# A change to a kernel

A Trainium2 kernel in raw Bass. Each change is traced through the code before it is run; then its result is given, and at the end why.

## The inputs

The reference program's inputs, by name, type and shape:

~~~text
x: float32 [8, 256, 128]
ctx_1024: float32 [8, 256, 128]
g_xattn: float32 [2]
g_ffn: float32 [2]
L0_xattn_Wq: float32 [128, 128]
L0_xattn_bq: float32 [128]
L0_xattn_Wk: float32 [128, 128]
L0_xattn_bk: float32 [128]
L0_xattn_Wv: float32 [128, 128]
L0_xattn_bv: float32 [128]
L0_xattn_Wo: float32 [128, 128]
L0_xattn_bo: float32 [128]
L0_ffn_integration_weight: float32 [128]
L0_ffn_mu: float32 [128]
L0_ffn_router_w1: float32 [128, 32]
L0_ffn_router_b1: float32 [32]
L0_ffn_router_w2: float32 [32, 8]
L0_ffn_router_b2: float32 [8]
L0_ffn_halt_w1: float32 [128, 32]
L0_ffn_halt_b1: float32 [32]
L0_ffn_halt_w2: float32 [32, 1]
L0_ffn_halt_b2: float32 [1]
L0_ffn_expert_w1: float32 [8, 256, 64]
L0_ffn_expert_b1: float32 [8, 64]
L0_ffn_expert_w2: float32 [8, 64, 384]
L0_ffn_expert_b2: float32 [8, 384]
L0_ffn_shared_w1: float32 [256, 64]
L0_ffn_shared_b1: float32 [64]
L0_ffn_shared_w2: float32 [64, 384]
L0_ffn_shared_b2: float32 [384]
L0_ffn_shared_weight: float32 []
L0_ffn_refine_w1: float32 [128, 256]
L0_ffn_refine_b1: float32 [256]
L0_ffn_refine_w2: float32 [256, 128]
L0_ffn_refine_b2: float32 [128]
L1_ffn_Wr: float32 [128, 8]
L1_ffn_br: float32 [8]
L1_ffn_W1: float32 [8, 128, 512]
L1_ffn_b1: float32 [8, 512]
L1_ffn_W2: float32 [8, 128, 512]
L1_ffn_b2: float32 [8, 512]
L1_ffn_W3: float32 [8, 512, 128]
L1_ffn_b3: float32 [8, 128]
~~~

## The kernel

This version passes the check below. Parts that the changes do not touch are left out, as marked.

~~~python
from contextlib import ExitStack
import concourse.bass as bass
from concourse import mybir
F32 = mybir.dt.float32
F32R = mybir.dt.float32r
BF16 = mybir.dt.bfloat16
U32 = mybir.dt.uint32
U16 = mybir.dt.uint16
F8 = mybir.dt.float8e4
ALU = mybir.AluOpType
ACT = mybir.ActivationFunctionType
AX = mybir.AxisListType
B, S, D = 8, 256, 128
T = B * S
P = 128
NT = T // P
CH = 512
NC = T // CH
TC = CH // P
BC = CH // S
H, HD = 16, 8
PAIRS = H // 2
GROUPS = H // 4
ROWS = 6 * HD
EPS = 1e-5
E = 8
HID = 64
DT = 0.1
FF = 512
MT = FF // P
ONE_BF16 = 0x3F80
CAP = 40.0
class Chain:
    def __init__(self, engine, semaphore):
        self.engine, self.semaphore, self.n = engine, semaphore, 0
    def then(self, instruction):
        instruction.then_inc(self.semaphore, 1)
        self.n += 1
    def wait(self):
        self.engine.wait_ge(self.semaphore, self.n)
def flamingo(nc, a, out):
    ctx = ExitStack()
    with ctx:
        def sb(name, shape, dt=F32):
            return ctx.enter_context(nc.sbuf_tensor(name, shape, dt))
        def sem(name):
            return ctx.enter_context(nc.semaphore(name))
# ... lines 48 to 53 left out
        meanvar = sb("meanvar", [P, NT, 2])
        rstd = sb("rstd", [P, NT])
        minus_half = sb("minus_half", [P, NT])
# ... lines 57 to 65 left out
        eb2 = sb("eb2", [P, 3 * D])
        choice_rows = sb("choice_rows", [P, 6])
        eb2_rest = sb("eb2_rest", [P, 3 * D])
        eb2_parts = sb("eb2_parts", [P, 2, 3 * D], BF16)
        eb2_rows = sb("eb2_rows", [P, 2, 3 * D], BF16)
# ... lines 71 to 81 left out
        fw2 = sb("fw2", [P, 2, D])
        iw = sb("iw", [P, D])
        fb2 = sb("fb2", [P, D])
        stage_a = ctx.enter_context(ExitStack())
        def sa(name, shape, dt=F32):
            return stage_a.enter_context(nc.sbuf_tensor(name, shape, dt))
# ... lines 88 to 110 left out
        def parts_view(memory):
            return memory[:, 0:3 * CH].bitcast(BF16).rearrange("p (s r n) -> p s r n", s=2, r=3)
# ... lines 113 to 116 left out
        def sm(name, shape, dt=F32):
            return stage_b.enter_context(nc.sbuf_tensor(name, shape, dt))
# ... lines 119 to 146 left out
        def sc(name, shape, dt=F32):
            return stage_c.enter_context(nc.sbuf_tensor(name, shape, dt))
# ... lines 149 to 178 left out
        stacked = nc.dram_tensor("stacked", [2, D, 6, T], BF16).ap()
        bank = [ctx.enter_context(nc.psum_tensor(f"bank{i}", [P, CH], F32)) for i in range(8)]
# ... lines 181 to 187 left out
        stats_ready = sem("stats_ready")
        rstd_ready = sem("rstd_ready")
# ... lines 190 to 193 left out
        xT_psum = sem("xT_psum")
# ... lines 195 to 213 left out
        y_psum = sem("y_psum")
        x1_ready = sem("x1_ready")
        dve_step = sem("dve_step")
        pool_step = sem("pool_step")
        out_done = sem("out_done")
        weights_in = sem("weights_in")
        route_zero = sem("route_zero")
        eb2_ready = sem("eb2_ready")
        selectors_in = sem("selectors_in")
        router_psum = sem("router_psum")
# ... lines 224 to 276 left out
        added = sem("added")
        fb2_ready = sem("fb2_ready")
        N_CONSTS = 9
        N_WEIGHTS = 23
        block = ctx.enter_context(nc.Block())
        def chunk(c):
            return slice(c * CH, (c + 1) * CH)
        def gate_use(it, c):
            return (4 + 3 * it) * c + 4 * NC * it
        @block.sync
        def _(sp):
# ... lines 288 to 292 left out
            for c in range(1, NC):
                sp.dma_start(x[:, c * TC:(c + 1) * TC, :], xv[:, c * TC:(c + 1) * TC, :]).then_inc(x_in[c], 16)
            for dst, src in ((rw1, "rw1"), (rw2, "rw2"), (rb1, "rb1"), (ew1, "ew1"), (eb1, "eb1"), (ew2, "ew2"), (eb2, "eb2"),
                             (choice_rows, "choice_rows"), (sw1, "sw1"), (sb1, "sb1"), (sw2, "sw2"), (sb2, "sb2"), (hw2, "hw2"),
                             (mu, "mu"), (iota24, "iota24"), (fw1, "fw1"), (fb1, "fb1"), (fw2, "fw2")):
                sp.dma_start(dst[:], a[src]).then_inc(weights_in, 16)
            for dst, src in ((rb2, "rb2"), (hb2, "hb2"), (iw, "iw"), (fb2, "fb2")):
                sp.dma_start(dst[:], a[src].partition_broadcast(P)).then_inc(weights_in, 16)
            sp.dma_start(shared_w[:, 0:1], a["shared_w"].partition_broadcast(P)).then_inc(weights_in, 16)
            for c in range(NC):
                sp.wait_ge(parts_ready, c + 1)
                pc = parts_of[c]
                for s, r0, r1, lo in ((0, 0, 3, 0), (0, 3, 4, 2), (0, 4, 6, 1)):
                    sp.dma_start(stacked[s, :, r0:r1, chunk(c)], pc[:, s, lo:lo + r1 - r0, :]).then_inc(stacked_out[c], 16)
                for r0, r1, part in ((0, 3, 2), (3, 5, 1), (5, 6, 0)):
                    sp.dma_start(stacked[1, :, r0:r1, chunk(c)],
                                 pc[:, 1, part:part + 1, :].to_broadcast([P, r1 - r0, CH])).then_inc(stacked_out[c], 16)
                sp.wait_ge(stacked_out[c], 96)
                sp.wait_ge(ks_zero, c + 1)
                for h in range(2):
                    rows = slice(ROWS * h, ROWS * h + ROWS)
                    view = stacked.rearrange("s (p a d) r n -> s a (d r) p n", a=2, d=HD)
                    sp.dma_start(qs[rows, :, chunk(c)], view[0, h, :, :, chunk(c)]).then_inc(stacks_in[c], 16)
                    sp.dma_start(ks[rows, :, h, chunk(c)], view[1, h, :, :, chunk(c)]).then_inc(stacks_in[c], 16)
                    sp.dma_start(ks[96:102, :, h, chunk(c)].bitcast(U16), a["max_rows"][h].rearrange("r (p n) -> r p n", p=PAIRS)).then_inc(stacks_in[c], 16)
            sp.wait_ge(x1_ready, B)
            sp.dma_start(choice_sel.bitcast(U16), a["choice_sel"]).then_inc(selectors_in, 16)
            sp.dma_start(weight_sel, a["weight_sel"]).then_inc(selectors_in, 16)
            sp.wait_ge(gate_psum, gate_use(1, NC))
            sp.dma_start(ctxT2[:], a["ctxT"]).then_inc(ctx2_in, 16)
            cv = a["ctx"].rearrange("(t p) f -> p t f", p=P)
            for c in range(NC):
                sp.dma_start(ctxm[:, c * TC:(c + 1) * TC, :], cv[:, c * TC:(c + 1) * TC, :]).then_inc(ctx2_in, 16)
            for dst, src in ((wr, a["wr"]), (br, a["br"].partition_broadcast(P)), (b12, a["b12"]), (b3, a["b3"]), (iota8, a["iota8"])):
                sp.dma_start(dst[:], src).then_inc(small2_in, 16)
            for e in range(E):
                if e >= 2:
                    sp.wait_ge(down_psum, NC * (e - 1))
                    sp.wait_ge(w12_ready, e - 1)
                sp.dma_start(w12[:, e % 2, 0, :], a["w1"][e]).then_inc(w_in[e], 16)
                sp.dma_start(w12[:, e % 2, 1, :], a["w2"][e]).then_inc(w_in[e], 16)
                sp.dma_start(w3[:, e % 2, :, :], a["w3"][e]).then_inc(w_in[e], 16)
            ov = out.rearrange("(t p) f -> p t f", p=P)
            for c in range(NC):
                sp.wait_ge(added, NC * (E - 1) + c + 1)
                sp.dma_start(ov[:, c * TC:(c + 1) * TC, :], x[:, c * TC:(c + 1) * TC, :]).then_inc(out_done, 16)
            sp.wait_ge(out_done, 16 * NC)
        @block.gpsimd
        def _(pool):
            steps = Chain(pool, pool_step)
            nc.gpsimd.memset(minus_half[:], -0.5)
            steps.then(nc.gpsimd.memset(v_aug[:], 1.0))
            for c in range(NC):
                nc.gpsimd.memset(ks[:, :, :, chunk(c)].bitcast(F32), 0.0).then_inc(ks_zero, 1)
            def rstd_of(norm):
                for c in range(NC):
                    pool.wait_ge(stats_ready, NC * norm + c + 1)
                    r = rstd[:, c * TC:(c + 1) * TC]
                    steps.then(nc.gpsimd.tensor_scalar(r, meanvar[:, c * TC:(c + 1) * TC, 1], EPS, None, ALU.add))
                    steps.wait()
                    nc.gpsimd.tensor_tensor(r, r, minus_half[:, 0:TC], ALU.pow).then_inc(rstd_ready, 1)
            rstd_of(0)
            pool.wait_ge(bo_gated, 1)
            for c in range(NC):
                pool.wait_ge(xn_ready, c + 1)
                xc = x[:, c * TC:(c + 1) * TC, :]
                nc.gpsimd.tensor_tensor(xc, xc, bo[:].rearrange("p (o f) -> p o f", o=1).to_broadcast([P, TC, D]), ALU.add).then_inc(xb_ready, 1)
            for b in range(B):
                if b % BC == 0:
                    pool.wait_ge(v_ready, b // BC + 1)
                if b >= BC:
                    pool.wait_ge(pv_done, GROUPS * (b - BC + 1))
                nc.gpsimd.tensor_copy(v_aug[:, b % BC, :, :, 0:HD], v_all[:, 2 * b:2 * b + 2, :, :]).then_inc(v_aug_ready, 1)
            pool.wait_ge(weights_in, 16 * N_WEIGHTS)
            for i in range(3):
                part = eb2_parts[:, 0, :]
                steps.then(nc.gpsimd.tensor_copy(part, eb2[:]))
                steps.wait()
                for k in range(2):
                    rows = choice_rows[:, 3 * k + i:3 * k + i + 1]
                    if i == 0:
                        steps.then(nc.gpsimd.tensor_scalar(eb2_rows[:, k, :], part, rows, None, ALU.mult))
                    else:
                        steps.then(nc.gpsimd.tensor_scalar(eb2_parts[:, 1, :], part, rows, None, ALU.mult))
                        steps.wait()
                        steps.then(nc.gpsimd.tensor_tensor(eb2_rows[:, k, :], eb2_rows[:, k, :], eb2_parts[:, 1, :], ALU.add))
                    steps.wait()
                if i < 2:
                    steps.then(nc.gpsimd.tensor_tensor(eb2[:], eb2[:], part, ALU.subtract))
                    steps.wait()
            pool.sem_inc(eb2_ready, 1)
            for i in range(2):
                nc.gpsimd.tensor_tensor(fw2[:, i, :], fw2[:, i, :], iw[:], ALU.mult)
            nc.gpsimd.tensor_tensor(fb2[:], fb2[:], iw[:], ALU.mult).then_inc(fb2_ready, 1)
            rstd_of(1)
            pool.wait_ge(x1_ready, B)
            nc.gpsimd.memset(route, 0.0).then_inc(route_zero, 1)
            for c in range(NC):
                pool.wait_ge(xn_ready, NC + c + 1)
                pool.wait_ge(xT_psum, NC + c + 1)
                pool.wait_ge(fb2_ready, 1)
                xc = xn[:, c * TC:(c + 1) * TC, :]
                steps.then(nc.gpsimd.tensor_tensor(xc, xc, fb2[:].rearrange("p (o f) -> p o f", o=1).to_broadcast([P, TC, D]), ALU.add))
            pool.wait_ge(chosen_ready, 16)
            for it in range(2):
                for c in range(NC):
                    n = it * NC + c
                    for j in range(4):
                        e = 4 * n + j
                        pool.wait_ge(gelu_done, 5 * n + j + 1)
                        nc.gpsimd.tensor_tensor(hidden[:, 1, j, c, :], unmasked[:, e % 2, :], chosen[:, 1, j, c, :], ALU.mult).then_inc(masked_second, 1)
            rstd_of(2)
            def split_weights(e):
                pool.wait_ge(w_in[e], 48)
                if e >= 2:
                    pool.wait_ge(up_psum, NC * MT * (e - 1))
                steps.then(nc.gpsimd.tensor_copy(w12_hi[:, e % 2, :, :], w12[:, e % 2, :, :]))
                steps.wait()
                nc.gpsimd.tensor_tensor(w12_lo[:, e % 2, :, :], w12[:, e % 2, :, :], w12_hi[:, e % 2, :, :].bitcast(F32),
                                        ALU.subtract).then_inc(w12_ready, 1)
            pool.wait_ge(x2_ready, NC)
            split_weights(0)
            rstd_of(3)
            for c in range(NC):
                pool.wait_ge(xT_ready, 3 * NC + c + 1)
                pool.wait_ge(xT_hi_ready, c + 1)
                nc.gpsimd.tensor_tensor(xT_lo[:, chunk(c)], xT[:, chunk(c)], xT_hi[:, chunk(c)].bitcast(F32), ALU.subtract).then_inc(xT_lo_ready, 1)
            for e in range(1, E):
                split_weights(e)
        @block.scalar
        def _(act):
# ... lines 424 to 428 left out
            for c in range(NC):
                act.wait_ge(xT_psum, c + 1)
                nc.scalar.copy(xT[:, chunk(c)], bank[4 * (c % 2)][:]).then_inc(xT_ready, 1)
                act.wait_ge(qkv_psum, c + 1)
# ... lines 433 to 440 left out
            for b in range(B):
                for h in range(H):
# ... lines 443 to 447 left out
                    act.wait_ge(s2_ready, H * b + h + 1)
                    if h == 4 and b == 0:
                        act.wait_ge(stacked_out[2], 96)
                    if h % 4 == 0 and g >= 2:
                        act.wait_ge(pv_done, g - 1)
                    nc.scalar.activation(probs[:, g % 2, h % 4, :, :], s2[h % 2][:].rearrange("p (k q) -> p k q", k=2), ACT.Exp,
                                         scale=float(HD) ** -0.5).then_inc(exp_done, 1)
            act.wait_ge(weights_in, 16 * N_WEIGHTS)
            for c in range(NC):
                act.wait_ge(xT_psum, NC + c + 1)
                nc.scalar.copy(xT[:, chunk(c)], bank[c][:]).then_inc(xT_ready, 1)
                act.wait_ge(router_psum, c + 1)
# ... lines 460 to 474 left out
            def gelus(it, c):
                n = NC * it + c
                for j in range(4):
                    e = 4 * n + j
                    act.wait_ge(hidden_psum, 5 * n + j + 1)
                    if e >= 2:
                        act.wait_ge(masked_first, e - 1)
                        act.wait_ge(masked_second, e - 1)
                    nc.scalar.activation(unmasked[:, e % 2, :], bank[(5 * n + j) % 2][:], ACT.Gelu, bias=eb1[:, j:j + 1]).then_inc(gelu_done, 1)
                act.wait_ge(hidden_psum, 5 * n + 5)
                nc.scalar.activation(shared_h[:, c, :], bank[(5 * n + 4) % 2][0:96, :], ACT.Gelu, bias=sb1[:, 0:1]).then_inc(gelu_done, 1)
            def softplus(it, c):
                for k in range(3):
                    u = 3 * (NC * it + c) + k
                    act.wait_ge(capped_ready, u + 1)
                    t = soft[:, k, c % 2, :]
                    steps.then(nc.scalar.activation(t, t, ACT.Exp))
                    steps.wait()
                    nc.scalar.activation(t, t, ACT.Ln, bias=1.0).then_inc(ln_done, 1)
            def sigmoids(it, c):
                n = NC * it + c
                if n:
                    act.wait_ge(state_ready, n)
                outs = [(halt, hb2[:, 0:1])] + [(sig_g[:, k, :], sb2[:, 2:3] if k == 0 else 0.0) for k in range(3)]
                if it:
                    outs += [(sig_a[:, k, :], sb2[:, 0:1] if k == 0 else 0.0) for k in range(3)]
                for i, (dst, bias) in enumerate(outs):
                    w = gate_use(it, c) + i
                    act.wait_ge(gate_psum, w + 1)
                    nc.scalar.activation(dst[:] if i == 0 else dst, bank[5 + w % 3][:], ACT.Sigmoid, bias=bias).then_inc(sigmoid_done, 1)
            for it in range(2):
                for c in range(NC):
# ... lines 507 to 513 left out
            for c in range(NC):
                for m in range(2):
                    act.wait_ge(refine_psum, 2 * c + m + 1)
                    if c >= 1 and m == 0:
                        act.wait_ge(refined_psum, c)
                    nc.scalar.activation(w2t[:, m, :], bank[m][:], ACT.Gelu, bias=fb1[:, m:m + 1]).then_inc(refine_h_ready, 1)
            for c in range(NC):
                act.wait_ge(xT_psum, 2 * NC + c + 1)
                nc.scalar.copy(xT[:, chunk(c)], bank[4 + c][:]).then_inc(xT_ready, 1)
            for b in range(B + 1):
# ... lines 524 to 536 left out
            for c in range(NC):
                act.wait_ge(xT_psum, 3 * NC + c + 1)
                nc.scalar.copy(xT[:, chunk(c)], bank[c][:]).then_inc(xT_ready, 1)
            for c in range(NC):
# ... lines 541 to 553 left out
        def _(dve):
            steps = Chain(dve, dve_step)
            def layer_norm_stats(c):
                for t in range(c * TC, (c + 1) * TC):
                    steps.then(nc.vector.bn_stats(stats[:, t, :], x[:, t, :]))
                steps.wait()
                for t in range(c * TC, (c + 1) * TC):
                    last = nc.vector.bn_aggr(meanvar[:, t, :], stats[:, t, :])
                last.then_inc(stats_ready, 1)
            def layer_norm_apply(c, n):
                dve.wait_ge(rstd_ready, n)
                for t in range(c * TC, (c + 1) * TC):
                    last = nc.vector.tensor_scalar(xn[:, t, :], x[:, t, :], meanvar[:, t, 0:1], rstd[:, t:t + 1],
                                                   ALU.subtract, ALU.mult)
                last.then_inc(xn_ready, 1)
            for c in range(NC):
                dve.wait_ge(x_in[c], 16)
                layer_norm_stats(c)
            dve.wait_ge(consts_in, 16 * N_CONSTS)
            steps.then(nc.vector.tensor_copy(identb[:], ident[:]))
            dve.wait_ge(tg_ready, 1)
            nc.vector.tensor_scalar(bo[:], bo[:], tg[:, 0:1], None, ALU.mult).then_inc(bo_gated, 1)
            for c in range(NC):
                layer_norm_apply(c, c + 1)
            for c in range(NC):
                dve.wait_ge(qkv_psum, c + 1)
                vb = bank[4 * (c % 2) + 3][:].rearrange("p (t f) -> p t f", f=D)
                nc.vector.tensor_tensor(v_all[:, c * TC:(c + 1) * TC].rearrange("p t h d -> p t (h d)"), vb,
                                        bv[:].rearrange("p (o f) -> p o f", o=1).to_broadcast([P, TC, D]), ALU.add).then_inc(v_ready, 1)
                for s in range(2):
                    pc = parts_of[c][:, s]
                    dve.wait_ge(qk_high, 4 * c + 2 * s + 2)
                    nc.vector.tensor_tensor(rest[:, s, :], qk[:, s, :], pc[:, 2, :], ALU.subtract).then_inc(qk_used, 1)
                    dve.wait_ge(qk_used, 2 * c + s + 1)
                    steps.then(nc.vector.tensor_copy(pc[:, 1, :], rest[:, s, :]))
                    steps.wait()
                    last = nc.vector.tensor_tensor(pc[:, 0, :], rest[:, s, :], pc[:, 1, :], ALU.subtract)
                    if s == 0:
                        steps.then(last)
                last.then_inc(parts_ready, 1)
            def maxima(b, p):
                n = PAIRS * b + p
                dve.wait_ge(s1_ready, n + 1)
                i, j = s1[n % 2]
                for h, bk in enumerate((i, j)):
                    last = nc.vector.tensor_reduce(negmax[:, p, h, :], bank[bk][:].rearrange("p (q k) -> p q k", q=2), AX.X, ALU.max, negate=True)
                last.then_inc(max_done, 1)
            def split_maxima(b):
                dve.wait_ge(max_done, PAIRS * (b + 1))
                if b:
                    dve.wait_ge(maxT_psum, 2 * b)
                hi, mid, lo = (max_parts[:, :, :, :, i].rearrange("p q r h -> p r h q") for i in range(3))
                steps.then(nc.vector.tensor_copy(hi, negmax[:]))
                steps.wait()
                steps.then(nc.vector.tensor_tensor(max_rest[:], negmax[:], hi, ALU.subtract))
                steps.wait()
                steps.then(nc.vector.tensor_copy(mid, max_rest[:]))
                steps.wait()
                nc.vector.tensor_tensor(lo, max_rest[:], mid, ALU.subtract).then_inc(max_parts_ready, 1)
            def normalise(b, half):
                n = 2 * b + half
                dve.wait_ge(pv_done, GROUPS * b + 2 * half + 2)
                if b >= 2 and half == 0:
                    dve.wait_ge(y_psum, b - 1)
                if n == 0:
                    dve.wait_ge(stacked_out[1], 96)
                if n:
                    dve.wait_ge(attn_ready, n)
                steps.then(nc.vector.transpose(sumsT[:].rearrange("p i r -> p (i r)"), o[half][:]))
                steps.wait()
                steps.then(nc.vector.reciprocal(recip[:], sumsT[:, :, HD]))
                steps.wait()
                steps.then(nc.vector.transpose(recips[:].rearrange("p a q -> p (a q)"), recip[:].rearrange("p (i o) -> p i o", o=1).to_broadcast([P, CH // 32, 32])))
                steps.wait()
                nc.vector.tensor_tensor(attnT[:, b % BC, 2 * half:2 * half + 2, :], o[half][:].rearrange("p (a q) -> p a q", a=2),
                                        recips[:], ALU.mult).then_inc(attn_ready, 1)
            def residual(b):
                dve.wait_ge(y_psum, b + 1)
                if b % BC == 0:
                    dve.wait_ge(xb_ready, b // BC + 1)
                xb = x[:, 2 * b:2 * b + 2, :].rearrange("p t f -> p (t f)")
                nc.vector.scalar_tensor_tensor(xb, s2[0][:, 0:2 * D], tg[:, 0:1], xb, ALU.mult, ALU.add).then_inc(x1_ready, 1)
            for p in range(PAIRS):
                maxima(0, p)
            split_maxima(0)
            for b in range(B):
                for p in range(PAIRS):
                    if p == 3 and b > 0:
                        residual(b - 1)
                    if p == 5 and b > 0 and b % BC == 0:
                        dve.wait_ge(x1_ready, b)
                        layer_norm_stats(b // BC - 1)
                    if b + 1 < B:
                        maxima(b + 1, p)
                if b + 1 < B:
                    split_maxima(b + 1)
                normalise(b, 0)
                normalise(b, 1)
            residual(B - 1)
            dve.wait_ge(x1_ready, B)
            layer_norm_stats(NC - 1)
            for c in range(NC):
                layer_norm_apply(c, NC + c + 1)
            dve.wait_ge(logits_psum, 1)
            dve.wait_ge(weights_in, 16 * N_WEIGHTS)
            steps.then(nc.vector.tensor_tensor(logits, bank[6][:, 0:NT * E].rearrange("p (t e) -> p t e", e=E),
                                               rb2[:].rearrange("p (o e) -> p o e", o=1).to_broadcast([P, NT, E]), ALU.add))
            steps.wait()
            for t in range(NT):
                steps.then(nc.vector.max(top[:, t, :], logits[:, t, :]))
            steps.wait()
            for t in range(NT):
                steps.then(nc.vector.max_index(top_at[:, t, :], top[:, t, :], logits[:, t, :]))
            nc.vector.tensor_tensor(gap, top[:, :, 1], top[:, :, 0], ALU.subtract).then_inc(gap_ready, 1)
            steps.wait()
            steps.then(nc.vector.tensor_copy(top_atf, top_at[:, :, 0:2]))
            steps.wait()
            dve.wait_ge(route_zero, 1)
            for k in range(2):
                nc.vector.tensor_tensor(route[:, :, 32 * k:32 * k + 24], iota24[:].rearrange("p (o e) -> p o e", o=1).to_broadcast([P, NT, 24]),
                                        top_atf[:, :, k:k + 1].to_broadcast([P, NT, 24]), ALU.is_equal)
            dve.wait_ge(exp_gap_ready, 1)
            steps.then(nc.vector.tensor_scalar(shared_w[:, 2:3], shared_w[:, 1:2], 1.0, None, ALU.add))
            steps.then(nc.vector.tensor_scalar(gap, w_first, 1.0, None, ALU.add))
            steps.wait()
            steps.then(nc.vector.reciprocal(shared_w[:, 2:3], shared_w[:, 2:3]))
            steps.then(nc.vector.reciprocal(gap, gap))
            steps.wait()
            steps.then(nc.vector.tensor_tensor(shared_w[:, 3:4], shared_w[:, 2:3], shared_w[:, 1:2], ALU.mult))
            steps.wait()
            steps.then(nc.vector.tensor_scalar(route[:, :, 64], gap, shared_w[:, 3:4], None, ALU.mult))
            steps.wait()
            nc.vector.tensor_tensor(route[:, :, 96], route[:, :, 64], w_first, ALU.mult).then_inc(route_ready, 1)
            for c in range(NC):
                dve.wait_ge(routeT_psum, c + 1)
                nc.vector.tensor_copy(routeT32[:, c, :], bank[c][:]).then_inc(routeT32_ready, 1)
# ... lines 690 to 695 left out
            def mask_first(it, c):
                for j in range(4):
                    e = 4 * (NC * it + c) + j
                    dve.wait_ge(gelu_done, 5 * (NC * it + c) + j + 1)
                    nc.vector.tensor_tensor(hidden[:, 0, j, c, :], unmasked[:, e % 2, :], chosen[:, 0, j, c, :], ALU.mult).then_inc(masked_first, 1)
            def softplus(it, c):
                def capped(k):
                    u = 3 * (NC * it + c) + k
                    dve.wait_ge(soft_psum, u + 1)
                    nc.vector.tensor_scalar(soft[:, k, c % 2, :], bank[2 + u % 3][:], sb2[:, 1:2] if k == 0 else 0.0, CAP,
                                            ALU.add, ALU.min).then_inc(capped_ready, 1)
                def uncapped(k):
                    u = 3 * (NC * it + c) + k
                    dve.wait_ge(ln_done, u + 1)
                    t = soft[:, k, c % 2, :]
                    nc.vector.scalar_tensor_tensor(t, bank[2 + u % 3][:], sb2[:, 1:2] if k == 0 else 0.0, t, ALU.add, ALU.max).then_inc(soft_done, 1)
                capped(0)
                capped(1)
# ... lines 714 to 717 left out
            def scale_first(c):
                s = [soft[:, k, c % 2, :] for k in range(3)]
                dve.wait_ge(soft_done, 3 * c + 3)
                steps.then(nc.vector.tensor_scalar(s[0], s[0], shared_w[:, 2:3], None, ALU.mult))
                steps.then(nc.vector.tensor_tensor(s[1], s[1], weight[:, 0, c, :], ALU.mult))
                steps.then(nc.vector.tensor_tensor(s[2], s[2], weight[:, 1, c, :], ALU.mult))
            def first_step(c):
# ... lines 725 to 728 left out
                steps.wait()
                steps.then(nc.vector.scalar_tensor_tensor(u, xc, mu[:, 0:1], halt[:], ALU.subtract, ALU.mult))
                dve.wait_ge(sigmoid_done, gate_use(0, c) + 2)
                steps.then(nc.vector.tensor_tensor(t[0], s[0], sig_g[:, 0, :], ALU.mult))
                steps.wait()
                steps.then(nc.vector.tensor_tensor(s[0], s[0], s[1], ALU.add))
                steps.wait()
                steps.then(nc.vector.tensor_tensor(s[0], s[0], s[2], ALU.add))
                steps.wait()
                steps.then(nc.vector.scalar_tensor_tensor(vc, s[0], -1.0, u, ALU.mult, ALU.mult))
                for k in range(1, 3):
                    dve.wait_ge(sigmoid_done, gate_use(0, c) + 2 + k)
                    steps.then(nc.vector.tensor_tensor(t[k], s[k], sig_g[:, k, :], ALU.mult))
                    steps.wait()
                    steps.then(nc.vector.tensor_tensor(t[0], t[0], t[k], ALU.add))
                    steps.wait()
                steps.then(nc.vector.scalar_tensor_tensor(t[0], t[0], -DT, u, ALU.mult, ALU.mult))
                steps.wait()
                nc.vector.tensor_tensor(xc, xc, t[0], ALU.add).then_inc(state_ready, 1)
            def scale_second(c):
                dve.wait_ge(soft_done, 3 * (NC + c) + 3)
                for k in range(3):
                    sk = soft[:, k, c % 2, :]
                    steps.then(nc.vector.scalar_tensor_tensor(sk, xT[:, chunk(c)], mu[:, 0:1], sk, ALU.subtract, ALU.mult))
            def second_step(c):
                s = [soft[:, k, c % 2, :] for k in range(3)]
                t = [w1t[:, k, :] for k in range(3)]
                xc, vc = xT[:, chunk(c)], v[:, c, :]
                for k in range(3):
                    dve.wait_ge(sigmoid_done, gate_use(1, c) + 2 + k)
                    gate = sig_g[:, k, :]
                    if k == 0:
                        steps.then(nc.vector.tensor_scalar(gate, gate, shared_w[:, 2:3], None, ALU.mult))
                    else:
                        steps.then(nc.vector.tensor_tensor(gate, gate, weight[:, k - 1, c, :], ALU.mult))
                for k in range(3):
                    dve.wait_ge(sigmoid_done, gate_use(1, c) + 5 + k)
                    steps.then(nc.vector.tensor_tensor(t[k], vc, sig_a[:, k, :], ALU.mult))
                    steps.wait()
                    steps.then(nc.vector.tensor_tensor(t[k], t[k], s[k], ALU.subtract))
                    steps.wait()
                    steps.then(nc.vector.tensor_tensor(t[k], t[k], sig_g[:, k, :], ALU.mult))
                    steps.wait()
                    if k:
                        steps.then(nc.vector.tensor_tensor(t[0], t[0], t[k], ALU.add))
                        steps.wait()
                steps.then(nc.vector.scalar_tensor_tensor(t[0], t[0], DT, halt[:], ALU.mult, ALU.mult))
                steps.wait()
                nc.vector.tensor_tensor(xc, xc, t[0], ALU.add).then_inc(state_ready, 1)
            for it in range(2):
                for c in range(NC):
                    mask_first(it, c)
                for c in range(0, NC, 2):
                    for d in (c, c + 1):
                        softplus(it, d)
                        (scale_second if it else scale_first)(d)
                    for d in (c, c + 1):
                        (second_step if it else first_step)(d)
            for c in range(NC):
                xc = x[:, c * TC:(c + 1) * TC, :].rearrange("p t f -> p (t f)")
                base = xn[:, c * TC:(c + 1) * TC, :].rearrange("p t f -> p (t f)")
                steps.then(nc.vector.scalar_tensor_tensor(xc, base, tg[:, 2:3], xc, ALU.mult, ALU.add))
                steps.wait()
                dve.wait_ge(refined_psum, c + 1)
                nc.vector.scalar_tensor_tensor(xc, bank[2 + c % 2][:], tg[:, 2:3], xc, ALU.mult, ALU.add).then_inc(x2_ready, 1)
                dve.wait_ge(x2_ready, c + 1)
                layer_norm_stats(c)
            for c in range(NC):
                layer_norm_apply(c, 2 * NC + c + 1)
            def fuse(b):
                dve.wait_ge(exp2_done, b + 1)
                steps.then(nc.vector.reciprocal(sums2[:, b, :], sums2[:, b, :]))
                steps.wait()
                steps.then(nc.vector.tensor_scalar(sums2[:, b, :], sums2[:, b, :], tg[:, 1:2], None, ALU.mult))
                steps.wait()
                dve.wait_ge(fused_psum, b + 1)
                for q in range(2):
                    xt = x[:, 2 * b + q, :]
                    last = nc.vector.scalar_tensor_tensor(xt, bank[4 + b % 2][:, q * D:(q + 1) * D], sums2[:, b, q:q + 1], xt, ALU.mult, ALU.add)
                last.then_inc(x3_ready, 1)
            for b in range(B + 2):
                if b < B:
                    dve.wait_ge(scores_psum, b + 1)
                    nc.vector.tensor_reduce(negmax2[:, b, :], bank[b % 2][:].rearrange("p (q k) -> p q k", q=2), AX.X, ALU.max,
                                            negate=True).then_inc(negmax2_ready, 1)
                if b > 1:
                    fuse(b - 2)
                    if b % BC == 1:
                        dve.wait_ge(x3_ready, b - 1)
                        layer_norm_stats(b // BC - 1)
            for c in range(NC):
                layer_norm_apply(c, 3 * NC + c + 1)
            dve.wait_ge(small2_in, 16 * 5)
            dve.wait_ge(logits2_psum, 1)
            steps.then(nc.vector.tensor_tensor(logits2[:], bank[6][:, 0:NT * E].rearrange("p (t e) -> p t e", e=E),
                                               br[:].rearrange("p (o e) -> p o e", o=1).to_broadcast([P, NT, E]), ALU.add))
            steps.wait()
            for t in range(NT):
                steps.then(nc.vector.max(top2[:, t, :], logits2[:, t, :]))
            steps.wait()
            for t in range(NT):
                steps.then(nc.vector.max_index(top2_at[:, t, :], top2[:, t, :], logits2[:, t, :]))
            nc.vector.tensor_tensor(gap2[:], top2[:, :, 1], top2[:, :, 0], ALU.subtract).then_inc(gap2_ready, 1)
            steps.wait()
            steps.then(nc.vector.tensor_copy(top2_atf[:], top2_at[:, :, 0:2]))
            steps.wait()
            for k in range(2):
                steps.then(nc.vector.tensor_tensor(is_top[:, k, :, :], iota8[:].rearrange("p (o e) -> p o e", o=1).to_broadcast([P, NT, E]),
                                                   top2_atf[:, :, k:k + 1].to_broadcast([P, NT, E]), ALU.is_equal))
            dve.wait_ge(w2nd_ready, 1)
            steps.then(nc.vector.tensor_scalar(gap2[:], w_top[:, 1, :], 1.0, None, ALU.add))
            steps.wait()
            steps.then(nc.vector.reciprocal(gap2[:], gap2[:]))
            steps.wait()
            steps.then(nc.vector.tensor_scalar(w_top[:, 0, :], gap2[:], tg[:, 3:4], None, ALU.mult))
            steps.wait()
            steps.then(nc.vector.tensor_tensor(w_top[:, 1, :], w_top[:, 1, :], w_top[:, 0, :], ALU.mult))
            steps.wait()
            for k in range(2):
                steps.then(nc.vector.tensor_tensor(is_top[:, k, :, :], is_top[:, k, :, :],
                                                   w_top[:, k, :].rearrange("p (t o) -> p t o", o=1).to_broadcast([P, NT, E]), ALU.mult))
            steps.wait()
            nc.vector.tensor_tensor(share[:], is_top[:, 0, :, :], is_top[:, 1, :, :], ALU.add).then_inc(share_ready, 1)
            for c in range(NC):
                dve.wait_ge(bias3_psum, c + 1)
                xc = x[:, c * TC:(c + 1) * TC, :].rearrange("p t f -> p (t f)")
                nc.vector.tensor_tensor(xc, xc, bank[6 + c % 2][:], ALU.add).then_inc(bias3_added, 1)
            dve.wait_ge(share_ready, 1)
            dve.wait_ge(bias3_added, NC)
            def add_expert(k):
                e, c = k // NC, k % NC
                dve.wait_ge(down_psum, k + 1)
                if k >= NC:
                    dve.wait_ge(added, k - NC + 1)
                for t in range(TC):
                    xt = x[:, c * TC + t, :]
                    last = nc.vector.scalar_tensor_tensor(xt, bank[4 + k % 2][:, t * D:(t + 1) * D], share[:, c * TC + t, e:e + 1], xt,
                                                          ALU.mult, ALU.add)
                last.then_inc(added, 1)
            for n in range(E * NC * MT):
                e, k, m = n // (NC * MT), n // MT, n % MT
                dve.wait_ge(silu_done, n + 1)
                if k >= 2 and m == 0:
                    dve.wait_ge(down_psum, k - 1)
                nc.vector.scalar_tensor_tensor(gated[:, k % 2, m, :], bank[2 * (n % 2) + 1][:], b12[:, 1, e, m:m + 1], silu_g[:, n % 2, :],
                                               ALU.add, ALU.mult).then_inc(gated_ready, 1)
                if m == 1 and k > 0:
                    add_expert(k - 1)
            add_expert(E * NC - 1)
        @block.tensor
        def _(pe):
            pe.wait_ge(consts_in, 16 * N_CONSTS)
            for c in range(NC):
# ... lines 882 to 886 left out
                for t in range(TC):
                    last = nc.tensor.transpose(bk[0][:, t * P:(t + 1) * P], xn[:, c * TC + t, :], ident[:])
                last.then_inc(xT_psum, 1)
                if c == 0:
                    pe.wait_ge(ctx_in, 16)
# ... lines 892 to 897 left out
            def scores_by_query(b, p):
                n = PAIRS * b + p
                if n >= 2:
                    pe.wait_ge(max_done, n - 1)
                for h in range(2):
                    for q in range(2):
                        last = nc.tensor.matmul(bank[s1[n % 2][h]][:, q * S:(q + 1) * S],
                                                qs[0:96, p, b * S + q * P:b * S + (q + 1) * P],
                                                ks[0:96, p, h, b * S:(b + 1) * S], start=True, stop=True)
                last.then_inc(s1_ready, 1)
            def transpose_maxima(b, half):
                if half == 0:
                    pe.wait_ge(max_parts_ready, b + 1)
                dst = bank[s1[half][0]][:].bitcast(BF16)
                for i in range(4):
                    for q in range(2):
                        last = nc.tensor.transpose(dst[96:102, i * S + q * P:i * S + (q + 1) * P],
                                                   max_parts[:, q, 4 * half + i, :, :].rearrange("p h r -> p (h r)"), identb[:])
                last.then_inc(maxT_psum, 1)
            def scores_by_key(b, h):
                n = H * b + h
                if n >= 2:
                    pe.wait_ge(exp_done, n - 1)
                for k in range(2):
                    last = nc.tensor.matmul(s2[h % 2][:, k * S:(k + 1) * S],
                                            ks[0:102, h // 2, h % 2, b * S + k * P:b * S + (k + 1) * P],
                                            qs[0:102, h // 2, b * S:(b + 1) * S], start=True, stop=True)
                last.then_inc(s2_ready, 1)
            def weigh_values(b, g):
                pe.wait_ge(exp_done, H * b + 4 * g + 4)
                if g % 2 == 0 and b:
                    pe.wait_ge(attn_ready, 2 * (b - 1) + g // 2 + 1)
                for k in range(2):
                    for j in range(4):
                        last = nc.tensor.matmul(o[g // 2][32 * j:32 * j + 32, (g % 2) * S:(g % 2 + 1) * S],
                                                v_aug[:, b % BC, k, 4 * g + j, :], probs[:, g % 2, j, k, :],
                                                start=(k == 0), stop=(k == 1), skip_group_check=True)
                last.then_inc(pv_done, 1)
            def project(b):
                pe.wait_ge(attn_ready, 2 * b + 2)
                for q in range(2):
                    for g in range(GROUPS):
                        last = nc.tensor.matmul(s2[0][:, q * D:(q + 1) * D], attnT[:, b % BC, g, q * P:(q + 1) * P], wo[:, g, :],
                                                start=(g == 0), stop=(g == GROUPS - 1))
                last.then_inc(y_psum, 1)
# ... lines 943 to 947 left out
            for b in range(B):
# ... lines 949 to 952 left out
                if (b + 1) % BC == 0 and b + 1 < B:
                    pe.wait_ge(stacks_in[(b + 1) // BC], 96)
                pe.wait_ge(v_aug_ready, b + 1)
                for h in range(H):
                    if h in (0, 3, H // 2):
                        pe.wait_ge(maxT_ready, 2 * b + 1 + (h > 0))
                    if h == 6 and b > 0:
                        pe.wait_ge(exp_done, H * b + 5)
                        project(b - 1)
                        pe.wait_ge(x1_ready, b)
                    scores_by_key(b, h)
                    if h % 2 == 1 and b + 1 < B:
# ... lines 965 to 968 left out
            project(B - 1)
            pe.wait_ge(weights_in, 16 * N_WEIGHTS)
            pe.wait_ge(x1_ready, B)
            pe.wait_ge(selectors_in, 32)
            def transpose_tiles(c, src, count, norm):
                pe.wait_ge(xn_ready, NC * norm + c + 1)
                for t in range(TC):
                    last = nc.tensor.transpose(bank[c][:, t * P:(t + 1) * P], src[:, c * TC + t, :], ident[:])
                last.then_inc(count, 1)
# ... lines 978 to 1011 left out
            pe.wait_ge(routeT32_ready, NC + 4 * NC)
            pe.wait_ge(eb2_ready, 1)
            def hidden_units(it, c):
                n = NC * it + c
                if it:
                    pe.wait_ge(state_ready, c + 1)
                for j in range(5):
# ... lines 1019 to 1028 left out
                    last.then_inc(hidden_psum, 1)
            def controller(dst, k, part, c):
                cols = slice(part * D, (part + 1) * D)
                if k == 0:
                    return nc.tensor.matmul(dst, sw2[:, cols], shared_h[:, c, :], start=True, stop=True)
                nc.tensor.matmul(dst, eb2_rows[:, k - 1, cols], routeT[:, c, :], start=True, stop=False)
                for j in range(4):
                    last = nc.tensor.matmul(dst, ew2[:, j, cols], hidden[:, k - 1, j, c, :], start=False, stop=(j == 3))
                return last
            def soft_parts(it, c):
                n = NC * it + c
                pe.wait_ge(gelu_done, 5 * n + 5)
                pe.wait_ge(masked_first, 4 * n + 4)
                pe.wait_ge(masked_second, 4 * n + 4)
                for k in range(3):
                    u = 3 * n + k
                    if u >= 3:
                        pe.wait_ge(soft_done, u - 2)
                    controller(bank[2 + u % 3][:], k, 1, c).then_inc(soft_psum, 1)
            def gate_parts(it, c):
                for i in range(7 if it else 4):
                    w = gate_use(it, c) + i
                    if w >= 3:
                        pe.wait_ge(sigmoid_done, w - 2)
                    dst = bank[5 + w % 3][:]
                    if i == 0:
                        last = nc.tensor.matmul(dst, hw2[:], shared_h[:, c, :], start=True, stop=True)
                    else:
                        last = controller(dst, (i - 1) % 3, 2 if i < 4 else 0, c)
                    last.then_inc(gate_psum, 1)
            for it in range(2):
                for c in range(NC):
                    hidden_units(it, c)
                for c in range(0, NC, 2):
# ... lines 1063 to 1065 left out
                    gate_parts(it, c + 1)
            pe.wait_ge(fb2_ready, 1)
            for c in range(NC):
                pe.wait_ge(state_ready, NC + c + 1)
# ... lines 1070 to 1082 left out
                last.then_inc(refined_psum, 1)
            def transpose_chunk(c, norm, first):
                pe.wait_ge(xn_ready, NC * norm + c + 1)
                for t in range(TC):
                    last = nc.tensor.transpose(bank[first + c][:, t * P:(t + 1) * P], xn[:, c * TC + t, :], ident[:])
                last.then_inc(xT_psum, 1)
            pe.wait_ge(soft_done, 6 * NC)
            pe.wait_ge(sigmoid_done, gate_use(1, NC))
# ... lines 1091 to 1167 left out
            def down(k):
                e, c = k // NC, k % NC
                pe.wait_ge(gated_ready, MT * (k + 1))
                if k >= 2:
                    pe.wait_ge(added, k - 1)
                for t in range(TC):
                    for m in range(MT):
                        last = nc.tensor.matmul(bank[4 + k % 2][:, t * D:(t + 1) * D], gated[:, k % 2, m, t * P:(t + 1) * P],
                                                w3[:, e % 2, m, :], start=(m == 0), stop=(m == MT - 1))
                last.then_inc(down_psum, 1)
# ... lines 1178 to 1182 left out
def lay_out(i, np):
# ... lines 1184 to 1187 left out
    rows = np.zeros((2, 6, PAIRS * CH), np.uint16)
# ... lines 1189 to 1191 left out
    choice_rows = np.zeros((P, 6), np.float32)
    choice_sel = np.zeros((P, 2, 4, P), np.uint16)
    weight_sel = np.zeros((P, 2, P), np.float32)
    eb2 = np.zeros((P, 3 * D), np.float32)
# ... lines 1196 to 1209 left out
    return {
# ... lines 1211 to 1216 left out
        "shared_w": f["shared_weight"].reshape(1), "iota24": np.broadcast_to(np.tile(np.arange(E, dtype=np.float32), 3), (P, 24)),
# ... lines 1218 to 1230 left out
_OUTS = [((8, 256, 128), 'float32')]
def kernel(**inputs):
# ... lines 1233 to 1242 left out
    for name, v in arrays.items():
        v = c(v)
        feed[f"in_{name}_dram"] = v
        a[name] = nc.dram_tensor(f"in_{name}_dram", v.shape, _mybir.dt.from_np(v.dtype), kind="ExternalInput").ap()
    out = nc.dram_tensor("out_0_dram", (T, D), F32, kind="ExternalOutput").ap()
# ... lines 1248 to 1251 left out
~~~

## The check

Each version is built for the chip and then run in the instruction-level simulator with its race detector on. The run must end, and the outputs must be finite and agree with the reference within bounds. A version can fail by a data race, a semaphore race, a deadlock, NaN or inf, wrong values, a read of memory that it has not written, or a refusal by the build. The simulator fills memory that was never written with NaN and refuses most reads of bytes that still belong to an earlier tile.

## Change 1, to the kernel above

~~~diff
--- before.py
+++ after.py
@@ -640,9 +640,12 @@
                 for p in range(PAIRS):
                     if p == 3 and b > 0:
                         residual(b - 1)
-                    if p == 5 and b > 0 and b % BC == 0:
-                        dve.wait_ge(x1_ready, b)
-                        layer_norm_stats(b // BC - 1)
+                    if b > 1 and b % BC == 1:
+                        if p == 1:
+                            dve.wait_ge(x1_ready, b - 1)
+                            layer_norm_stats(b // BC - 1)
+                        if p == 4:
+                            layer_norm_apply(b // BC - 1, NC + b // BC)
                     if b + 1 < B:
                         maxima(b + 1, p)
                 if b + 1 < B:
@@ -652,8 +655,7 @@
             residual(B - 1)
             dve.wait_ge(x1_ready, B)
             layer_norm_stats(NC - 1)
-            for c in range(NC):
-                layer_norm_apply(c, NC + c + 1)
+            layer_norm_apply(NC - 1, 2 * NC)
             dve.wait_ge(logits_psum, 1)
             dve.wait_ge(weights_in, 16 * N_WEIGHTS)
             steps.then(nc.vector.tensor_tensor(logits, bank[6][:, 0:NT * E].rearrange("p (t e) -> p t e", e=E),
@@ -793,8 +795,9 @@
                 nc.vector.scalar_tensor_tensor(xc, bank[2 + c % 2][:], tg[:, 2:3], xc, ALU.mult, ALU.add).then_inc(x2_ready, 1)
                 dve.wait_ge(x2_ready, c + 1)
                 layer_norm_stats(c)
-            for c in range(NC):
-                layer_norm_apply(c, 2 * NC + c + 1)
+                if c:
+                    layer_norm_apply(c - 1, 2 * NC + c)
+            layer_norm_apply(NC - 1, 3 * NC)
             def fuse(b):
                 dve.wait_ge(exp2_done, b + 1)
                 steps.then(nc.vector.reciprocal(sums2[:, b, :], sums2[:, b, :]))
@@ -816,8 +819,10 @@
                     if b % BC == 1:
                         dve.wait_ge(x3_ready, b - 1)
                         layer_norm_stats(b // BC - 1)
-            for c in range(NC):
-                layer_norm_apply(c, 3 * NC + c + 1)
+                    if b % BC == 0 and b > BC:
+                        dve.wait_ge(xT_psum, 3 * NC)
+                        layer_norm_apply(b // BC - 2, 3 * NC + b // BC - 1)
+            layer_norm_apply(NC - 1, 4 * NC)
             dve.wait_ge(small2_in, 16 * 5)
             dve.wait_ge(logits2_psum, 1)
             steps.then(nc.vector.tensor_tensor(logits2[:], bank[6][:, 0:NT * E].rearrange("p (t e) -> p t e", e=E),
~~~

### Trace

1. The diff, in order.
 - Hunk 1 (DVE attention loop): `layer_norm_stats(b // BC - 1)` moves from p == 5 of b = 2, 4, 6 to p == 1 of b = 3, 5, 7. A new `layer_norm_apply(b // BC - 1, NC + b // BC)` is added at p == 4 of those batches. It touches x, stats, meanvar, rstd, xn, `x1_ready`, `stats_ready`, `rstd_ready`, `xn_ready`.
 - Hunk 2: the four norm-1 applies after the loop become one, for chunk NC - 1 with count 2 * NC.
 - Hunk 3: norm-2 applies are interleaved with the refine loop, one chunk behind the stats.
 - Hunk 4: norm-3 applies for chunks 0 to 2 move into the fuse loop behind `xT_psum` 3 * NC, and the last stays after it.

2. Constants: B = 8, S = 256, CH = 512, so BC = 2, T = 2048, NC = 4, TC = 4, H = 16, GROUPS = 4, PAIRS = 8.

3. Hunk 1, stats. At b = 3, p = 1, `dve.wait_ge(x1_ready, 2)` asks for residual(0) and residual(1). These are issued at p = 3 of b = 1 and b = 2, earlier on DVE, so the wait is met. `layer_norm_stats(0)` reads tiles 0..3 of x, which are batches 0 and 1. At b = 5 the count is 4 and the chunk is 1; at b = 7 the count is 6 and the chunk is 2. After the loop chunk 3 follows `x1_ready` 8. The chunks and counts agree, and `stats_ready` climbs 5, 6, 7, 8.

4. Hunk 1, apply. At b = 3, p = 4, the call is `layer_norm_apply(0, 5)`, whose first line is `dve.wait_ge(rstd_ready, n)` with n = 5. Who raises `rstd_ready` to 5? The only printed incrementer is in `rstd_of` on Pool. `rstd_of(0)` gives 1 to 4. The fifth increment is the first trip of `rstd_of(1)`, which also waits for `stats_ready` 5, supplied by step 3. The remaining question is whether Pool can arrive at `rstd_of(1)` while DVE stands at b = 3, p = 4.

5. Pool's program order between the two calls holds the v_aug loop: `if b >= BC: pool.wait_ge(pv_done, GROUPS * (b - BC + 1))`, for b in 0..7. Its waits by Pool trip are:
 - b = 2: pv_done 4
 - b = 3: pv_done 8
 - b = 4: pv_done 12
 - b = 5: pv_done 16
 - b = 6: pv_done 20
 - b = 7: pv_done 24
 After that come `weights_in`, the eb2 work and the fw2/fb2 products, and only then `rstd_of(1)`. A semaphore wait holds Pool's later instructions, so it must see pv_done 24, meaning `weigh_values` complete for batches 0 to 5.

6. How far can pv_done go with DVE stopped? `weigh_values(b, g)` has `if g % 2 == 0 and b: pe.wait_ge(attn_ready, 2 * (b - 1) + g // 2 + 1)`. For b = 3, g = 0 it needs 5 and for g = 2 it needs 6. For b = 4, g = 0 it needs 7.
 `attn_ready` is incremented in `normalise`, twice per batch, after the p loop of that batch. When DVE enters b = 3, normalise has been issued for batches 0, 1 and 2, giving at most 6. The seventh increment is `normalise(3, 0)`, which is behind the blocked p = 4 in DVE's order.
 So batches 0 to 3 can finish, giving pv_done = 4 * 4 = 16, and batch 4's first group cannot start.

7. Could the omitted PE lines around the calls of `weigh_values` change that? The wait sits inside the printed function. The order of calls does not supply an `attn_ready` increment, because the increment is attached to the DVE instruction in `normalise`. `normalise(4, ...)` would in turn need `pv_done` of batch 4, so nothing skips ahead.

8. Closing the circle with values:
 - DVE at b = 3, p = 4 waits for rstd_ready 5 and holds 4.
 - Pool in the v_aug loop passes b = 5 with pv_done 16, then at b = 6 waits for 20.
 - PE waits in weigh_values(4, 0) for attn_ready 7 and holds 6, or stops earlier for other DVE products such as the maxima of batch 4, whose pairs from p = 4 on are also behind the stop.
 - attn_ready 7 needs DVE.
 The engines are DVE, Pool and PE, and no timing choice alters it. The Trainium skill's page on debugging hangs names exactly this class: an unsatisfiable set of dependencies or semaphore waits.

9. Did the earlier code have this circle? Its applies stood after the b loop. By then DVE had issued normalise through batch 7, so pv_done 24 was reachable and Pool came to `rstd_of(1)` freely. The stats at p == 5 waited only on `x1_ready`. The new edge is therefore only the apply inside the loop.

10. Hunk 2: `layer_norm_apply(3, 8)` waits for rstd_ready 8, and xn_ready would total 8. The counts agree, but the line is not reached.

11. Hunk 3: at c = 1 the call is `layer_norm_apply(0, 9)`. Pool's `rstd_of(2)` comes after the masked_second loop, which depends on gelu work already consumed by the state steps. It waits for stats_ready 9 from c = 0. The xn chunk c - 1 overwritten was read as `base` one trip earlier on DVE, and `x2_ready` c has been waited for since. Last: c = 3 asks 11, then 12. No circle appears here.

12. Hunk 4: b = 4, 6, 8 call applies 0, 1, 2 with 13, 14, 15. Stats for those chunks are issued at b = 3, 5, 7. Pool's `rstd_of(3)` follows `x2_ready` 4 and `split_weights(0)`, which needs only w_in[0]; the SP loads of expert 0 hang on `gate_psum`, long complete. The wait on `xT_psum` 12 covers the norm-2 transposes that read xn before it is overwritten. The final apply asks 16, with stats issued at b = 9. This is sound as printed.

13. Weighing: hunks 2 to 4 show no fault in the printed lines. Hunk 1 places a wait on DVE whose producer, Pool, is queued behind work that needs two further batches from DVE. The stop is certain on every schedule and comes in the first attention phase, before any output is stored. The forecast is a hang at DVE's b = 3, p = 4, with Pool held at v_aug batch 6.

Verdict before the run: it deadlocks (chance of passing: 2 in 100).

### Result

The version deadlocked.

~~~text
DeadlockException: Deadlock detected!
simulate(): machine quiescent with 29 timeline(s) still parked — deadlock:
  core 0 I-145: parked on SemWait { wait: SyncWait { sync_type: semaphore, id: 140, ant_name: Some("x1_ready"), wait_mode: sem_ge_imm, wait_value: Some(8), wait_reg: None }, receive_overhead_ns: 0 }
  core 0 I-2067: parked on SemWait { wait: SyncWait { sync_type: semaphore, id: 108, ant_name: Some("rstd_ready"), wait_mode: sem_ge_imm, wait_value: Some(5), wait_reg: None }, receive_overhead_ns: 7 }
  core 0 I-248: parked on SemWait { wait: SyncWait { sync_type: semaphore, id: 137, ant_name: Some("pv_done"), wait_mode: sem_ge_imm, wait_value: Some(16), wait_reg: None }, receive_overhead_ns: 35 }
[cut]
~~~

## Trying a fix

Steps 4 to 8 found the fault: DVE's `rstd_ready` 5 comes from the in-loop apply. Step 8 misplaces Pool: `pv_done` 16 is its wait at b = 5, so batch 3 is incomplete. Pool must supply the first two chunks' rstd between `v_aug` copies, before that wait.

~~~diff
--- before.py
+++ after.py
@@ -345,6 +345,6 @@
             for c in range(NC):
                 nc.gpsimd.memset(ks[:, :, :, chunk(c)].bitcast(F32), 0.0).then_inc(ks_zero, 1)
-            def rstd_of(norm):
-                for c in range(NC):
+            def rstd_of(norm, chunks=range(NC)):
+                for c in chunks:
                     pool.wait_ge(stats_ready, NC * norm + c + 1)
                     r = rstd[:, c * TC:(c + 1) * TC]
@@ -364,4 +364,6 @@
                     pool.wait_ge(pv_done, GROUPS * (b - BC + 1))
                 nc.gpsimd.tensor_copy(v_aug[:, b % BC, :, :, 0:HD], v_all[:, 2 * b:2 * b + 2, :, :]).then_inc(v_aug_ready, 1)
+                if b % BC == 0 and b > BC:
+                    rstd_of(1, range(b // BC - 2, b // BC - 1))
             pool.wait_ge(weights_in, 16 * N_WEIGHTS)
             for i in range(3):
@@ -385,5 +387,5 @@
                 nc.gpsimd.tensor_tensor(fw2[:, i, :], fw2[:, i, :], iw[:], ALU.mult)
             nc.gpsimd.tensor_tensor(fb2[:], fb2[:], iw[:], ALU.mult).then_inc(fb2_ready, 1)
-            rstd_of(1)
+            rstd_of(1, range(NC - 2, NC))
             pool.wait_ge(x1_ready, B)
             nc.gpsimd.memset(route, 0.0).then_inc(route_zero, 1)
~~~

Copies 4 and 6 need `pv_done` 12 and 20, both reached before DVE enters b = 3 and b = 5. Pool then answers `stats_ready` 5 and 6. Chunks 2 and 3 follow the copies, after `pv_done` 24, so counts 5 to 8 stay in order. The main risk is the earlier write of `xn`: left-out lines may let it share bytes with parts still read by chunk 3's DMAs, which would show as a race. Chance of passing: 73 in 100.

The patched version passed the check.

The run confirms that the per-chunk supply ends the deadlock; the patched version was not run on a chip. It cures the fault and keeps the early applies. "before that wait" is false for the second chunk: its rstd follows copy 6, before the wait at b = 7. Copies 5 and 7 now wait for `stats_ready` 5 and 6, and chunk 2's rstd could move before the `weights_in` wait. The `xn` worry was a guess at left-out lines.

## Why change 1 failed

The decisive rule is that Pool executes its waits in program order, and the code gives that order: a producer queued behind a wait cannot serve the engine that must first satisfy that wait. Before the change, the applies stood after the batch loop, so DVE had already issued everything those waits need. A chip would hang too. The debugging-hangs page names unsatisfiable semaphore waits as a cause. The chip is not run.

The trace in hindsight. The forecast of a deadlock was right, with Pool placed one trip too late. Steps 4 and 5 decided it, and they hold.

Step 6 is false in "batches 0 to 3 can finish, giving pv_done = 4 * 4 = 16", since the count stayed below 16. Step 8 is false in "passes b = 5 with pv_done 16, then at b = 6 waits for 20", and step 13 in "Pool held at v_aug batch 6".

Step 8's alternative is the likely course. DVE has issued the maxima of batch 4 for p = 0 to 3, so `max_done` stops at 36, while `scores_by_query(4, 6)` waits for 37. That its call lies inside PE's batch 3 rests on left-out lines.

The failing run did not reach what steps 10 to 12 describe. The patched version ran those lines together and passed; none of them was tested alone.

To carry over. When a wait is moved earlier on one engine, find its producer in the other engine's program order, and check every wait queued before that producer against what the first engine has issued by the new stopping point, including smaller products such as the maxima.
